# A change to a kernel

A Trainium2 kernel in raw Bass. Each change is traced through the code before it is run; then its result is given, and at the end why.

## The kernel

This version passes the check below.

~~~python
from contextlib import ExitStack
import concourse.bass as bass
from concourse import mybir
ALU = mybir.AluOpType
ACT = mybir.ActivationFunctionType
AX = mybir.AxisListType
F32 = mybir.dt.float32
BF16 = mybir.dt.bfloat16
I32 = mybir.dt.int32
P = 128
EPS = 1e-5
GATE_FLOOR = 0.25
NEG_HUGE = -3.0e38
EULER = 2.718281828459045
def adaln_block(nc, x, a_param, w_in, w_a, rw1, rb1, rw2, rb2, w1, b1, w2, b2, c, wmod, out):
    B, T, D = x.shape
    NH, HB, _ = w_in.shape
    HID = rw1.shape[1]
    NE = rw2.shape[1]
    TOK = B * T
    NT = TOK // P
    GT = 4
    G = GT * P
    NG = TOK // G
    GPB = NG // B
    HC = HID // P
    TOPK = 2
    HALVES = 2
    SL = HALVES * P
    REG = TOK + SL
    ROW = D + 2
    WE = HID + HC
    U = 4
    TILES = (TOPK * TOK + NE * (SL - 1)) // SL
    KT = TOK // SL
    RG = 2
    RB = RG * GT
    NR = NG // RG
    assert D == P and HC == GT and B == 2 and NG == 8 and TILES >= 3 * U
    x_t = x.rearrange("b (n p) d -> p (b n) d", p=P)
    out_t = out.rearrange("b (n p) d -> p (b n) d", p=P)
    with ExitStack() as ctx:
        def sb(name, shape, dt=F32):
            return ctx.enter_context(nc.sbuf_tensor(name, shape, dt))
        def ps(name, shape, dt=F32):
            return ctx.enter_context(nc.psum_tensor(name, shape, dt))
        def sem(name):
            return ctx.enter_context(nc.semaphore(name))
        sorted_rows = nc.dram_tensor("sorted_rows", [NE * REG + SL, ROW], F32)
        expert_out = nc.dram_tensor("expert_out", [TOPK * TOK, D], F32)
        xs = sb("xs", [P, NT, D])
        wx_bd = sb("wx_bd", [P, P])
        wa_bd = sb("wa_bd", [P, P])
        rw1_s = sb("rw1_s", [P, HID])
        rw2_s = sb("rw2_s", [P, HC, NE])
        rb2_s = sb("rb2_s", [1, NE])
        w1_s = sb("w1_s", [P, NE * WE])
        w2_s = sb("w2_s", [P, NE * HC * D])
        wmod_s = sb("wmod_s", [P, 6 * D])
        NSM = B + 1 + HC + NE * HC
        small = sb("small", [NSM, P])
        smallT = sb("smallT", [P, NSM])
        cT = smallT[:, 0:B]
        apar = smallT[:, B:B + 1]
        rb1_s = smallT[:, B + 1:B + 1 + HC]
        b1_c = smallT[:, B + 1 + HC:NSM].rearrange("p (e h) -> p e h", h=HC)
        wx_c = sb("wx_c", [P, HB])
        wa_c = sb("wa_c", [P, HB])
        csil = sb("csil", [P, 3, B])
        csil_b = sb("csil_b", [P, B, P])
        softp = sb("softp", [P, 8])
        modc = sb("modc", [P, 6, B])
        gac = sb("gac", [P, 3, B])
        sbB = sb("sbB", [P, B, D])
        cbB = sb("cbB", [P, B, D])
        gbB = sb("gbB", [P, B, D])
        gbS = sb("gbS", [P, B, D])
        ident = sb("ident", [P, P])
        before = sb("before", [P, P], BF16)
        ones_bf = sb("ones_bf", [P, P], BF16)
        ones_row = sb("ones_row", [1, P])
        half_neg = sb("half_neg", [P, GT])
        euler = sb("euler", [P, RB])
        b2_in = sb("b2_in", [P, NE * D // P])
        b2_r = sb("b2_r", [P, 2, NE * D // P])
        b2_p = sb("b2_p", [P, 3, NE * D // P], BF16)
        b2_s = sb("b2_s", [3, NE * D], BF16)
        st1 = sb("st1", [P, NT, 6])
        mv1 = sb("mv1", [P, NT, 2])
        ve1 = sb("ve1", [P, NT])
        rs1 = sb("rs1", [P, NT])
        st2 = sb("st2", [P, NT, 6])
        mv2 = sb("mv2", [P, NT, 2])
        ve2 = sb("ve2", [P, NT])
        rs2 = sb("rs2", [P, NT])
        xn = sb("xn", [P, 2, GT, D])
        hT = sb("hT", [P, TOK])
        tx = sb("tx", [P, TOK])
        ta = sb("ta", [P, 2, G])
        av = sb("av", [P, TOK])
        qv = sb("qv", [P, TOK])
        yv = hT
        rows = sb("rows", [P, NT, TOPK, ROW])
        h2T = sb("h2T", [P, 2, G])
        hr = [z[:, 0:HC * G].rearrange("p (h t) -> p h t", h=HC) for z in (av, qv)]
        iota_i = sb("iota_i", [P, 256], I32)
        eid = sb("eid", [P, RB, NE])
        eid8 = sb("eid8", [P, RB, NE])
        ereg = sb("ereg", [P, RB, NE])
        lg = sb("lg", [P, RB, NE])
        t1 = sb("t1", [P, RB, NE])
        t2 = sb("t2", [P, RB, NE])
        mk = sb("mk", [P, TOPK, RB, NE])
        best = sb("best", [P, TOPK, RB])
        bidx = sb("bidx", [P, TOPK, RB])
        mboth = sb("mboth", [P, NT, NE], BF16)
        mcum = sb("mcum", [P, NR + 1, NE])
        mcum_b = sb("mcum_b", [P, NR + 1, NE], BF16)
        msum = sb("msum", [P, NE])
        dlt = sb("dlt", [P, 2, RB])
        edl = sb("edl", [P, 2, RB])
        prb = sb("prb", [P, 2, RB])
        slots = sb("slots", [P, RB, NE])
        slotf = sb("slotf", [P, TOPK, NT])
        sloti = sb("sloti", [P, TOPK, NT], I32)
        padr = sb("padr", [P, HALVES, ROW])
        cf = sb("cf", [1, NE])
        kslots = sb("kslots", [1, KT])
        tauf = sb("tauf", [1, TILES])
        cmpk = sb("cmpk", [1, NE, KT])
        te = sb("te", [1, NE])
        sinc = sb("sinc", [1, NE])
        one8 = sb("one8", [1, NE])
        cmpt = sb("cmpt", [1, TILES, NE])
        cmpu = sb("cmpu", [1, TILES, NE])
        tf = sb("tf", [1, 5, TILES])
        tab_row = sb("tab_row", [1, TILES], I32)
        tab_e = sb("tab_e", [1, TILES], I32)
        pad_f = sb("pad_f", [1, NE])
        pad_i = sb("pad_i", [1, NE], I32)
        spare = [0]
        def in_tx(n):
            spare[0] += n
            assert spare[0] <= TOK
            return tx[:, spare[0] - n:spare[0]]
        xr = in_tx(U * HALVES * ROW).rearrange("p (u n r) -> p u n r", u=U, n=HALVES)
        hsT = in_tx(2 * HC * SL).rearrange("p (r h t) -> p r h t", r=2, h=HC)
        yo = in_tx(2 * HALVES * D).rearrange("p (r n d) -> p r n d", r=2, n=HALVES)
        xT = h2T[:, :, 0:SL]
        w1_t = sb("w1_t", [P, 2, WE])
        y01 = av[:, 0:2 * TOPK * G].rearrange("p (r k n d) -> p r k n d", r=2, k=TOPK, d=D)
        fo = qv[:, 0:4 * G].rearrange("p (r k n d) -> p r k n d", r=2, k=2, d=D)
        bank = [ps(f"bank{i}", [P, 512]) for i in range(8)]
        def sems(*names):
            return [sem(n) for n in names]
        s_x = sems(*(f"s_x{g}" for g in range(NG)))
        s_small, s_wmod, s_wc, s_rw, s_w1, s_w2, s_b2in, s_b2s = sems(
            "s_small", "s_wmod", "s_wc", "s_rw", "s_w1", "s_w2", "s_b2in", "s_b2s")
        s_zero, s_ident, s_const, s_wsel, s_wbd, s_turned, s_cols, s_absa, s_ecs, s_esp, s_cs = sems(
            "s_zero", "s_ident", "s_const", "s_wsel", "s_wbd", "s_turned", "s_cols", "s_absa", "s_ecs",
            "s_esp", "s_cs")
        s_modc, s_modb, s_modok, s_softp, s_modrow, s_b2p, s_dve = sems(
            "s_modc", "s_modb", "s_modok", "s_softp", "s_modrow", "s_b2p", "s_dve")
        s_var1, s_rstd1, s_xn, s_xnT, s_hT, s_z, s_ta, s_exp, s_u, s_m, s_y, s_yT = sems(
            "s_var1", "s_rstd1", "s_xn", "s_xnT", "s_hT", "s_z", "s_ta", "s_exp", "s_u", "s_m", "s_y", "s_yT")
        s_res, s_var2, s_rstd2, s_h2, s_h2t, s_h2T, s_dup, s_rl1, s_hr, s_lg, s_lgc, s_mask, s_pos = sems(
            "s_res", "s_var2", "s_rstd2", "s_h2", "s_h2t", "s_h2T", "s_dup", "s_rl1", "s_hr", "s_lg", "s_lgc",
            "s_mask", "s_pos")
        s_dlt, s_edl, s_slot, s_disp, s_cnt, s_tab, s_pad = sems(
            "s_dlt", "s_edl", "s_slot", "s_disp", "s_cnt", "s_tab", "s_pad")
        s_xr = sems(*(f"s_xr{i}" for i in range(U)))
        s_txp, s_xT, s_w1t, s_l1, s_hs, s_l2, s_yo, s_fin = sems(
            "s_txp", "s_xT", "s_w1t", "s_l1", "s_hs", "s_l2", "s_yo", "s_fin")
        s_sc = sems(*(f"s_sc{i}" for i in range(U)))
        s_y01 = sems("s_y01a", "s_y01b")
        s_out = sems("s_outa", "s_outb")
        rows_i = rows[:, :, :, :].bitcast(I32)
        padr_i = padr[:, :, :].bitcast(I32)
        xr_i = xr.bitcast(I32)
        block = ctx.enter_context(nc.Block())
        def cols(g):
            return slice(g * G, (g + 1) * G)
        def tiles(g):
            return slice(g * GT, (g + 1) * GT)
        def blk(r):
            return slice(r * RB, (r + 1) * RB)
        PLAN = [stage.split(":") for stage in """
            ln1s:0 ln1s:1 setup:0 ln1n:0 ln1n:1 mod:0 ln1s:2 mod:1 gate:0 ln1n:2 ln1s:3 mod:2 gate:1 ln1n:3 mod:3
            gate:2 gate:3 late:0 mult:0 mult:1 mult:2 mult:3
            scan:0 scan:1 ln2s:0 scan:2 ln2s:1 scan:3 ln2s:2 ln2n:0 rout:0 ln2s:3 ln2n:1 ln1s:4 ln1s:5 logi:0
            rout:1 ln2n:2 ln1n:4 ln1s:6 ln1n:5 logi:1 ln2n:3 ln1s:7 top:0 mod:4 mod:5 pos:0 disp:0 disp:1
            gate:4 ln1n:6 mod:6 gate:5 ln1n:7 mod:7 gate:6 gate:7 mult:4 mult:5 mult:6 mult:7
            rout:2 scan:4 scan:5 logi:2 ln2s:4 scan:6 rout:3 ln2s:5 scan:7 logi:3 ln2s:6 ln2n:4 top:1 ln2s:7
            ln2n:5 rout:4 pos:1 disp:2 logi:4 rout:5 disp:3 ln2n:6 logi:5 ln2n:7 top:2 rout:6 pos:2 disp:4
            disp:5 logi:6 rout:7 logi:7 top:3 pos:3 disp:6 disp:7""".split()]
        PLAN = [(name, int(n)) for name, n in PLAN]
        def run(stages):
            for name, n in PLAN:
                if name in stages:
                    stages[name](n)
        TURNS = [(name, g) for name, g in PLAN if name in ("ln1n", "scan", "ln2n")]
        READ = {"ln1n": s_hT, "scan": s_res, "ln2n": s_h2T}
        READER = {"ln1n": "ln1n", "scan": "ln2s", "ln2n": "ln2n"}
        for (name, g), later in zip(TURNS, TURNS[2:]):
            assert PLAN.index((READER[name], g)) < PLAN.index(later), (name, g, later)
        def turn_bank(name, g):
            return bank[TURNS.index((name, g)) % 2]
        def wait_turn_bank(pe, name, g):
            n = TURNS.index((name, g))
            if n >= 2:
                before_name, before_g = TURNS[n - 2]
                pe.wait_ge(READ[before_name], before_g + 1)
        LOOPS = (TILES - 3) // U
        def expert_steps(eng, body, last):
            for s in range(U):
                body(s, s)
            with eng.Fori(1, LOOPS) as n:
                for u in range(U):
                    body(n * U + u, u)
            for s in range(LOOPS * U, last):
                body(s, s % U)
        def static(s):
            return isinstance(s, int)
        def rounds(s, u):
            return (s - u) // U + 1
        @block.sync
        def _(sp):
            sp.dma_start(xs[:, tiles(0), :], x_t[:, tiles(0), :]).then_inc(s_x[0], 16)
            sp.dma_start(wmod_s[:, :], wmod).then_inc(s_wmod, 16)
            for g in range(1, GPB):
                sp.dma_start(xs[:, tiles(g), :], x_t[:, tiles(g), :]).then_inc(s_x[g], 16)
            sp.dma_start(rw1_s[:, :], rw1).then_inc(s_rw, 16)
            sp.dma_start(rw2_s[:, :, :], rw2.rearrange("(c p) e -> p c e", p=P)).then_inc(s_rw, 16)
            sp.dma_start(rb2_s[:, :], rb2.rearrange("(a e) -> a e", a=1)).then_inc(s_rw, 16)
            sp.dma_start(b2_in[:, :], b2.rearrange("e (q n) -> (e q) n", q=P // NE)).then_inc(s_b2in, 16)
            for g in range(GPB, NG):
                sp.dma_start(xs[:, tiles(g), :], x_t[:, tiles(g), :]).then_inc(s_x[g], 16)
            for e in range(NE):
                sp.dma_start(w1_s[:, e * WE:e * WE + HID], w1[e]).then_inc(s_w1, 16)
                sp.dma_start(w2_s[:, e * HC * D:(e + 1) * HC * D].rearrange("p (c d) -> p c d", c=HC),
                             w2[e].rearrange("(c p) d -> p c d", p=P)).then_inc(s_w2, 16)
            sp.wait_ge(s_b2p, 1)
            for k in range(3):
                sp.dma_start(b2_s[k:k + 1, :], b2_p[:, k, :]).then_inc(s_b2s, 16)
            def padding(row):
                sp.dma_start(sorted_rows[row, :].rearrange("(n p) r -> p n r", p=P),
                             padr[:, :, :]).then_inc(s_pad, 16)
            sp.wait_ge(s_const, 8)
            padding(slice(NE * REG, NE * REG + SL))
            sp.wait_ge(s_tab, 1)
            for e in range(NE):
                padding(bass.ds(sp.value_load(pad_i[0:1, e:e + 1], min_val=e * REG, max_val=e * REG + TOK), SL))
            sp.wait_ge(s_pad, 16 * (NE + 1))
            sp.wait_ge(s_disp, 16 * TOPK * NT)
            def load(s, u):
                r = sp.value_load(tab_row[0:1, bass.ds(s, 1)], min_val=0, max_val=NE * REG)
                if not (static(s) and s < U):
                    sp.wait_ge(s_sc[u], 16 * HALVES * (rounds(s, u) - 1))
                sp.dma_start(xr[:, u, :, :], sorted_rows[bass.ds(r, SL), :]
                             .rearrange("(n p) r -> p n r", p=P)).then_inc(s_xr[u], 16)
            expert_steps(sp, load, TILES)
            for u in range(U):
                sp.wait_ge(s_sc[u], 16 * HALVES * ((TILES - 1 - u) // U + 1))
            for g in range(NG):
                if g >= 2:
                    sp.wait_ge(s_fin, g - 1)
                for k in range(TOPK):
                    sp.dma_start(y01[:, g % 2, k, :, :],
                                 expert_out[k * TOK + g * G:k * TOK + (g + 1) * G, :]
                                 .rearrange("(n p) d -> p n d", p=P)).then_inc(s_y01[g % 2], 16)
        @block.gpsimd
        def _(pool):
            p = nc.gpsimd
            p.memset(ident[:, :], 0.0).then_inc(s_zero, 1)
            p.memset(half_neg[:, :], -0.5).then_inc(s_const, 1)
            pool.wait_ge(s_zero, 1)
            p.affine_select(out=ident[:, :], in_=ident[:, :], compare_op=ALU.not_equal, fill=1.0,
                            base=0, pattern=[[-1, P]], channel_multiplier=1).then_inc(s_ident, 1)
            pool.wait_ge(s_wc, 32)
            for w_c, w_bd in ((wx_c, wx_bd), (wa_c, wa_bd)):
                blocks = w_bd[:, :].rearrange("p (h e) -> p h e", h=NH)
                ins = p.affine_select(out=blocks, in_=w_c[:, :].unsqueeze(1).to_broadcast([P, NH, HB]),
                                      compare_op=ALU.is_ge, fill=0.0, base=0, pattern=[[-HB, NH], [0, HB]],
                                      channel_multiplier=1)
            ins.then_inc(s_wsel, 1)
            pool.wait_ge(s_wsel, 1)
            for w_bd in (wx_bd, wa_bd):
                blocks = w_bd[:, :].rearrange("p (h e) -> p h e", h=NH)
                ins = p.affine_select(out=blocks, in_=blocks, compare_op=ALU.is_ge, fill=0.0, base=HB - 1,
                                      pattern=[[HB, NH], [0, HB]], channel_multiplier=-1)
            ins.then_inc(s_wbd, 1)
            def rstd1(g):
                pool.wait_ge(s_var1, g + 1)
                p.tensor_tensor(rs1[:, tiles(g)], ve1[:, tiles(g)], half_neg[:, :], ALU.pow).then_inc(s_rstd1, 1)
            def constants(_):
                p.memset(before[:, :], 1.0).then_inc(s_zero, 1)
                pool.wait_ge(s_zero, 2)
                p.affine_select(out=before[:, :], in_=before[:, :], compare_op=ALU.is_gt, fill=0.0,
                                base=0, pattern=[[1, P]], channel_multiplier=-1).then_inc(s_const, 1)
                p.memset(ones_bf[:, :], 1.0).then_inc(s_const, 1)
                p.memset(ones_row[:, :], 1.0).then_inc(s_const, 1)
                p.memset(euler[:, :], EULER).then_inc(s_const, 1)
                p.iota(iota_i[:, 0:RB * NE], pattern=[[0, RB], [1, NE]], base=0, channel_multiplier=0)
                p.iota(iota_i[0:1, 64:64 + KT], pattern=[[SL, KT]], base=0, channel_multiplier=0)
                p.iota(iota_i[0:1, 128:128 + TILES], pattern=[[1, TILES]], base=0,
                       channel_multiplier=0).then_inc(s_const, 1)
                for k in range(TOPK):
                    ins = p.iota(rows_i[:, :, k, D + 1], pattern=[[P, NT]], base=k * TOK, channel_multiplier=1)
                ins.then_inc(s_const, 1)
                p.memset(padr[:, :, :], 0.0).then_inc(s_zero, 1)
                pool.wait_ge(s_zero, 3)
                p.iota(padr_i[:, :, D + 1], pattern=[[P, HALVES]], base=TOPK * TOK,
                       channel_multiplier=1).then_inc(s_const, 1)
            def rstd2(g):
                pool.wait_ge(s_var2, g + 1)
                p.tensor_tensor(rs2[:, tiles(g)], ve2[:, tiles(g)], half_neg[:, :], ALU.pow).then_inc(s_rstd2, 1)
            def exp_delta(r):
                pool.wait_ge(s_dlt, r + 1)
                p.tensor_tensor(edl[:, r % 2, :], euler[:, :], dlt[:, r % 2, :], ALU.pow).then_inc(s_edl, 1)
            def dispatch(g):
                pool.wait_ge(s_slot, g // RG + 1)
                pool.wait_ge(s_dup, g + 1)
                for t in range(g * GT, (g + 1) * GT):
                    for k in range(TOPK):
                        p.indirect_dma_start(
                            sorted_rows[:, :], bass.IndirectOffsetOnAxis(ap=sloti[:, k, t:t + 1], axis=0),
                            rows[:, t, k, :], None).then_inc(s_disp, 16)
            run({"ln1s": rstd1, "late": constants, "ln2s": rstd2, "top": exp_delta, "disp": dispatch})
            last_row = pool.to_reg(TOPK * TOK - 1)
            for s in range(TILES):
                for n in range(HALVES):
                    pool.wait_ge(s_yo, HALVES * s + n + 1)
                    p.indirect_dma_start(
                        expert_out[:, :], bass.IndirectOffsetOnAxis(ap=xr_i[:, s % U, n, D + 1:D + 2], axis=0),
                        yo[:, s % 2, n, :], None, bounds_check=last_row, oob_is_err=False).then_inc(s_sc[s % U], 16)
        @block.scalar
        def _(act):
            act.dma_start(small[0:B, :], c).then_inc(s_small, 16)
            act.dma_start(small[B:B + 1, :], a_param.rearrange("(a p) -> a p", a=1)).then_inc(s_small, 16)
            act.dma_start(small[B + 1:B + 1 + HC, :], rb1.rearrange("(h p) -> h p", p=P)).then_inc(s_small, 16)
            act.dma_start(small[B + 1 + HC:NSM, :], b1.rearrange("e (h p) -> (e h) p", p=P)).then_inc(s_small, 16)
            act.dma_start(wx_c[:, :], w_in.rearrange("h d e -> (h d) e")).then_inc(s_wc, 16)
            act.dma_start(wa_c[:, :], w_a.rearrange("h d e -> (h d) e")).then_inc(s_wc, 16)
            act.wait_ge(s_cols, 1)
            nc.scalar.activation(csil[:, 0, :], cT, ACT.Exp, scale=-1.0).then_inc(s_ecs, 1)
            act.wait_ge(s_absa, 1)
            nc.scalar.activation(softp[:, 1:2], softp[:, 0:1], ACT.Exp, scale=-1.0).then_inc(s_esp, 1)
            def modulate(g):
                act.wait_ge(s_xnT, g + 1)
                if g == 0:
                    act.wait_ge(s_modok, 1)
                b = g // GPB
                nc.scalar.activation(hT[:, cols(g)], turn_bank("ln1n", g)[:, :], ACT.Identity,
                                     bias=modc[:, 0, b:b + 1], scale=gac[:, 0, b:b + 1]).then_inc(s_hT, 1)
            def gates(g):
                act.wait_ge(s_z, g + 1)
                nc.scalar.activation(tx[:, cols(g)], bank[2][:, :], ACT.Tanh, scale=0.5)
                nc.scalar.activation(ta[:, g % 2, :], bank[3][:, :], ACT.Tanh, scale=0.5).then_inc(s_ta, 1)
            def decay(g):
                if g == 0:
                    act.wait_ge(s_softp, 1)
                act.wait_ge(s_ta, g + 1)
                nc.scalar.activation(av[:, cols(g)], ta[:, g % 2, :], ACT.Exp, bias=softp[:, 6:7],
                                     scale=softp[:, 6:7])
                nc.scalar.activation(qv[:, cols(g)], ta[:, g % 2, :], ACT.Exp, bias=softp[:, 7:8],
                                     scale=softp[:, 7:8]).then_inc(s_exp, 1)
            def multiplier(g):
                act.wait_ge(s_u, g + 1)
                nc.scalar.activation(qv[:, cols(g)], qv[:, cols(g)], ACT.Sqrt, bias=gac[:, 2, 0:1],
                                     scale=-0.25).then_inc(s_m, 1)
            def router_copy(g):
                act.wait_ge(s_h2t, g + 1)
                if g >= 2:
                    act.wait_ge(s_rl1, HC * (g - 1))
                nc.scalar.copy(h2T[:, g % 2, :], turn_bank("ln2n", g)[:, :]).then_inc(s_h2T, 1)
                nc.scalar.copy(rows[:, tiles(g), 1, 0:D], rows[:, tiles(g), 0, 0:D]).then_inc(s_dup, 1)
            def router_silu(g):
                if g >= 2:
                    act.wait_ge(s_lg, g - 1)
                for h in range(HC):
                    act.wait_ge(s_rl1, HC * g + h + 1)
                    nc.scalar.activation(hr[g % 2][:, h, :], bank[4 + h % 2][:, :], ACT.Silu,
                                         bias=rb1_s[:, h:h + 1]).then_inc(s_hr, 1)
            def gates_and_decay(g):
                gates(g)
                decay(g)
            run({"ln1n": modulate, "gate": gates_and_decay, "mult": multiplier, "ln2n": router_copy,
                 "rout": router_silu})
            def hidden(s, u):
                for q in range(2):
                    act.wait_ge(s_l1, 2 * s + q + 1)
                    if q == 0 and not (static(s) and s < 2):
                        act.wait_ge(s_l2, 2 * (s - 1))
                    for h in (2 * q, 2 * q + 1):
                        ins = nc.scalar.activation(
                            hsT[:, u % 2, h, :], bank[2 + 2 * (u % 2) + q][:, (h % 2) * SL:(h % 2 + 1) * SL],
                            ACT.Silu, bias=w1_t[:, u % 2, HID + h:HID + h + 1])
                    ins.then_inc(s_hs, 1)
            expert_steps(act, hidden, TILES)
            for g in range(NG):
                act.wait_ge(s_fin, g + 1)
                act.dma_start(out_t[:, tiles(g), :], fo[:, g % 2, 1, :, :]).then_inc(s_out[g % 2], 16)
            for i in range(2):
                act.wait_ge(s_out[i], 16 * (NG // 2))
        @block.vector
        def _(dve):
            chain = [0]
            def link(ins):
                chain[0] += 1
                ins.then_inc(s_dve, 1)
                dve.wait_ge(s_dve, chain[0])
            v = nc.vector
            def stats(st, mv, ve, g, done):
                for t in range(g * GT, (g + 1) * GT):
                    ins = v.bn_stats(st[:, t, :], xs[:, t, :])
                link(ins)
                for t in range(g * GT, (g + 1) * GT):
                    ins = v.bn_aggr(mv[:, t, :], st[:, t, :])
                link(ins)
                v.tensor_scalar(ve[:, tiles(g)], mv[:, tiles(g), 1], EPS, None, ALU.add).then_inc(done, 1)
            def ln1_stats(g):
                dve.wait_ge(s_x[g], 16)
                stats(st1, mv1, ve1, g, s_var1)
            def ln1_norm(g):
                dve.wait_ge(s_rstd1, g + 1)
                if g >= 2:
                    dve.wait_ge(s_xnT, g - 1)
                for j in range(GT):
                    t = g * GT + j
                    ins = v.tensor_scalar(xn[:, g % 2, j, :], xs[:, t, :], mv1[:, t, 0:1], rs1[:, t:t + 1],
                                          ALU.subtract, ALU.mult)
                ins.then_inc(s_xn, 1)
            def setup(_):
                dve.wait_ge(s_turned, 1)
                v.tensor_copy(smallT[:, :], bank[7][:, 0:NSM]).then_inc(s_cols, 1)
                dve.wait_ge(s_cols, 1)
                v.scalar_tensor_tensor(softp[:, 0:1], apar, -1.0, apar, ALU.mult, ALU.max).then_inc(s_absa, 1)
                dve.wait_ge(s_ecs, 1)
                link(v.tensor_scalar(csil[:, 1, :], csil[:, 0, :], 1.0, None, ALU.add))
                link(v.reciprocal(csil[:, 2, :], csil[:, 1, :]))
                link(v.tensor_tensor(csil[:, 0, :], cT, csil[:, 2, :], ALU.mult))
                v.tensor_copy(csil_b[:, :, :], csil[:, 0, :].unsqueeze(2).to_broadcast([P, B, P])).then_inc(s_cs, 1)
                dve.wait_ge(s_modc, 1)
                link(v.tensor_copy(modc[:, :, :], bank[6][:, 0:6 * B].rearrange("p (i b) -> p i b", b=B)))
                v.memset(gac[:, 2, :], 0.25)
                v.tensor_scalar(gac[:, 0, :], modc[:, 1, :], 1.0, None, ALU.add).then_inc(s_modok, 1)
            def softplus():
                dve.wait_ge(s_esp, 1)
                link(v.tensor_scalar(softp[:, 2:3], softp[:, 1:2], 2.0, None, ALU.add))
                link(v.reciprocal(softp[:, 3:4], softp[:, 2:3]))
                link(v.tensor_tensor(softp[:, 2:3], softp[:, 1:2], softp[:, 3:4], ALU.mult))
                link(v.tensor_tensor(softp[:, 3:4], softp[:, 2:3], softp[:, 2:3], ALU.mult))
                link(v.tensor_scalar(softp[:, 4:5], softp[:, 3:4], 1 / 17, 1 / 15, ALU.mult, ALU.add))
                for k in range(13, 0, -2):
                    link(v.tensor_scalar(softp[:, 4:5], softp[:, 4:5], softp[:, 3:4], 1 / k, ALU.mult, ALU.add))
                link(v.tensor_scalar(softp[:, 5:6], apar, 0.0, 0.5, ALU.max, ALU.mult))
                link(v.tensor_scalar(softp[:, 4:5], softp[:, 4:5], softp[:, 2:3], softp[:, 5:6], ALU.mult, ALU.add))
                v.tensor_scalar(softp[:, 6:7], softp[:, 4:5], -8.0, None, ALU.mult)
                v.tensor_scalar(softp[:, 7:8], softp[:, 4:5], -16.0, None, ALU.mult).then_inc(s_softp, 1)
            def inputs_u(g):
                dve.wait_ge(s_exp, g + 1)
                v.tensor_scalar(qv[:, cols(g)], qv[:, cols(g)], 1.0, None, ALU.min).then_inc(s_u, 1)
                v.scalar_tensor_tensor(tx[:, cols(g)], tx[:, cols(g)], 1.0, hT[:, cols(g)],
                                       ALU.add, ALU.mult)
            def scan(g):
                b = g // GPB
                dve.wait_ge(s_m, g + 1)
                link(v.scalar_tensor_tensor(tx[:, cols(g)], tx[:, cols(g)], gac[:, 1, b:b + 1], qv[:, cols(g)],
                                            ALU.mult, ALU.mult))
                if g % GPB:
                    dve.wait_ge(s_y, g)
                init = 0.0 if g % GPB == 0 else yv[:, g * G - 1:g * G]
                v.tensor_tensor_scan(yv[:, cols(g)], av[:, cols(g)], tx[:, cols(g)], init,
                                     ALU.mult, ALU.add).then_inc(s_y, 1)
            def residual(g):
                dve.wait_ge(s_yT, g + 1)
                v.tensor_tensor(xs[:, tiles(g), :], turn_bank("scan", g)[:, :].rearrange("p (n d) -> p n d", d=D),
                                xs[:, tiles(g), :], ALU.add).then_inc(s_res, 1)
                dve.wait_ge(s_res, g + 1)
            def ln2_norm(g):
                b = g // GPB
                dve.wait_ge(s_rstd2, g + 1)
                for j in range(GT):
                    t = g * GT + j
                    ins = v.scalar_tensor_tensor(rows[:, t, 0, 0:D], xs[:, t, :], mv2[:, t, 0:1], cbB[:, b, :],
                                                 ALU.subtract, ALU.mult)
                link(ins)
                for j in range(GT):
                    t = g * GT + j
                    ins = v.scalar_tensor_tensor(rows[:, t, 0, 0:D], rows[:, t, 0, 0:D], rs2[:, t:t + 1],
                                                 sbB[:, b, :], ALU.mult, ALU.add)
                ins.then_inc(s_h2, 1)
            def top2(r):
                dve.wait_ge(s_lg, RG * (r + 1))
                v.tensor_copy(lg[:, :, :], bank[6][:, 0:RB * NE].rearrange("p (j e) -> p j e", e=NE)).then_inc(s_lgc, 1)
                dve.wait_ge(s_lgc, r + 1)
                for k in range(TOPK):
                    link(v.tensor_reduce(best[:, k, :], lg[:, :, :], AX.X, ALU.max))
                    link(v.tensor_tensor(t1[:, :, :], lg[:, :, :],
                                         best[:, k, :].unsqueeze(2).to_broadcast([P, RB, NE]), ALU.is_ge))
                    link(v.scalar_tensor_tensor(t2[:, :, :], t1[:, :, :], -float(NE), eid8[:, :, :],
                                                ALU.mult, ALU.add))
                    link(v.tensor_reduce(bidx[:, k, :], t2[:, :, :], AX.X, ALU.min))
                    link(v.tensor_tensor(mk[:, k, :, :], eid[:, :, :],
                                         bidx[:, k, :].unsqueeze(2).to_broadcast([P, RB, NE]), ALU.is_equal))
                    if k == 0:
                        link(v.scalar_tensor_tensor(lg[:, :, :], mk[:, 0, :, :], NEG_HUGE, lg[:, :, :],
                                                    ALU.mult, ALU.add))
                v.tensor_tensor(dlt[:, r % 2, :], best[:, 1, :], best[:, 0, :], ALU.subtract).then_inc(s_dlt, 1)
                link(v.tensor_tensor(mboth[:, blk(r), :], mk[:, 0, :, :], mk[:, 1, :, :], ALU.add))
                link(v.tensor_reduce(msum[:, :], mboth[:, blk(r), :].rearrange("p j e -> p e j"), AX.X, ALU.add))
                link(v.tensor_tensor(mcum[:, r + 1, :], mcum[:, r, :], msum[:, :], ALU.add))
                v.tensor_copy(mcum_b[:, r + 1, :], mcum[:, r + 1, :]).then_inc(s_mask, 1)
            def place(r):
                dve.wait_ge(s_edl, r + 1)
                link(v.tensor_scalar(prb[:, 0, :], edl[:, r % 2, :], 1.0, None, ALU.add))
                link(v.reciprocal(prb[:, 1, :], prb[:, 0, :]))
                v.tensor_copy(rows[:, blk(r), 0, D], prb[:, 1, :])
                v.tensor_tensor(rows[:, blk(r), 1, D], edl[:, r % 2, :], prb[:, 1, :], ALU.mult)
                dve.wait_ge(s_pos, r + 1)
                link(v.tensor_tensor(slots[:, :, :], bank[7][:, 0:RB * NE].rearrange("p (j e) -> p j e", e=NE),
                                     ereg[:, :, :], ALU.add))
                v.tensor_tensor(t1[:, :, :], slots[:, :, :], mk[:, 0, :, :], ALU.mult)
                link(v.tensor_tensor(t2[:, :, :], slots[:, :, :], mk[:, 1, :, :], ALU.mult))
                v.tensor_reduce(slotf[:, 0, blk(r)], t1[:, :, :], AX.X, ALU.add)
                link(v.tensor_reduce(slotf[:, 1, blk(r)], t2[:, :, :], AX.X, ALU.add))
                v.tensor_copy(sloti[:, :, blk(r)], slotf[:, :, blk(r)]).then_inc(s_slot, 1)
            def late(_):
                link(v.tensor_scalar(gac[:, 1, :], modc[:, 2, :], 0.0, 2.0, ALU.is_ge, ALU.mult))
                link(v.scalar_tensor_tensor(modc[:, 2, :], modc[:, 2, :], -1.0, modc[:, 2, :], ALU.mult, ALU.max))
                link(v.tensor_scalar(modc[:, 2, :], modc[:, 2, :], GATE_FLOOR, None, ALU.max))
                link(v.scalar_tensor_tensor(gac[:, 1, :], gac[:, 1, :], -1.0, modc[:, 2, :], ALU.add, ALU.mult))
                dve.wait_ge(s_modb, 1)
                for b in range(B):
                    m = bank[4 + b]
                    v.tensor_copy(sbB[:, b, :], m[:, 0:D])
                    v.tensor_scalar(cbB[:, b, :], m[:, D:2 * D], 1.0, None, ALU.add)
                    v.tensor_scalar(gbS[:, b, :], m[:, 2 * D:3 * D], 0.0, 2.0, ALU.is_ge, ALU.mult)
                    ins = v.tensor_copy(gbB[:, b, :], m[:, 2 * D:3 * D])
                ins.then_inc(s_modrow, 1)
                dve.wait_ge(s_modrow, 1)
                link(v.scalar_tensor_tensor(gbB[:, :, :], gbB[:, :, :], -1.0, gbB[:, :, :], ALU.mult, ALU.max))
                link(v.tensor_scalar(gbB[:, :, :], gbB[:, :, :], GATE_FLOOR, None, ALU.max))
                link(v.scalar_tensor_tensor(gbB[:, :, :], gbS[:, :, :], -1.0, gbB[:, :, :], ALU.add, ALU.mult))
                dve.wait_ge(s_b2in, 16)
                link(v.tensor_copy(b2_p[:, 0, :], b2_in[:, :]))
                link(v.tensor_tensor(b2_r[:, 0, :], b2_in[:, :], b2_p[:, 0, :], ALU.subtract))
                link(v.tensor_copy(b2_p[:, 1, :], b2_r[:, 0, :]))
                link(v.tensor_tensor(b2_r[:, 1, :], b2_r[:, 0, :], b2_p[:, 1, :], ALU.subtract))
                v.tensor_copy(b2_p[:, 2, :], b2_r[:, 1, :]).then_inc(s_b2p, 1)
                v.tensor_copy(w1_s[:, :].rearrange("p (e w) -> p e w", e=NE)[:, :, HID:WE], b1_c)
                constants()
            def constants():
                dve.wait_ge(s_const, 6)
                v.tensor_copy(eid[:, :, :], iota_i[:, 0:RB * NE].rearrange("p (j e) -> p j e", e=NE))
                v.tensor_copy(kslots[:, :], iota_i[0:1, 64:64 + KT])
                v.tensor_copy(tauf[:, :], iota_i[0:1, 128:128 + TILES])
                v.memset(mcum[:, 0, :], 0.0)
                v.memset(mcum_b[:, 0, :], 0.0)
                link(v.memset(one8[:, :], 1.0))
                v.tensor_scalar(eid8[:, :, :], eid[:, :, :], float(NE), None, ALU.add)
                link(v.tensor_scalar(ereg[:, :, :], eid[:, :, :], float(REG), None, ALU.mult))
            def gated_inputs(g):
                if g == 0:
                    softplus()
                inputs_u(g)
            def residual_stats(g):
                residual(g)
                stats(st2, mv2, ve2, g, s_var2)
            run({"ln1s": ln1_stats, "setup": setup, "ln1n": ln1_norm, "gate": gated_inputs, "late": late,
                 "scan": scan, "ln2s": residual_stats, "ln2n": ln2_norm, "top": top2, "pos": place})
            dve.wait_ge(s_cnt, 1)
            link(v.tensor_copy(cf[:, :], bank[7][0:1, 0:NE]))
            link(v.tensor_tensor(cmpk[:, :, :], cf[:, :].unsqueeze(2).to_broadcast([1, NE, KT]),
                                 kslots[:, :].unsqueeze(1).to_broadcast([1, NE, KT]), ALU.is_gt))
            link(v.tensor_reduce(te[:, :], cmpk[:, :, :], AX.X, ALU.add))
            link(v.tensor_tensor_scan(sinc[:, :], one8[:, :], te[:, :], 0.0, ALU.mult, ALU.add))
            link(v.tensor_tensor(cmpt[:, :, :], tauf[:, :].unsqueeze(2).to_broadcast([1, TILES, NE]),
                                 sinc[:, :].unsqueeze(1).to_broadcast([1, TILES, NE]), ALU.is_ge))
            link(v.tensor_tensor(cmpu[:, :, :], cmpt[:, :, :],
                                 te[:, :].unsqueeze(1).to_broadcast([1, TILES, NE]), ALU.mult))
            link(v.tensor_reduce(tf[:, 0, :], cmpt[:, :, :], AX.X, ALU.add))
            link(v.tensor_reduce(tf[:, 1, :], cmpu[:, :, :], AX.X, ALU.add))
            link(v.tensor_tensor(tf[:, 2, :], tauf[:, :], tf[:, 1, :], ALU.subtract))
            link(v.tensor_scalar(tf[:, 3, :], tf[:, 0, :], float(REG), None, ALU.mult))
            link(v.scalar_tensor_tensor(tf[:, 4, :], tf[:, 2, :], float(SL), tf[:, 3, :], ALU.mult, ALU.add))
            v.tensor_scalar(tab_row[:, :], tf[:, 4, :], float(NE * REG), None, ALU.min)
            v.tensor_scalar(tab_e[:, :], tf[:, 0, :], float(NE - 1), None, ALU.min)
            link(v.tensor_tensor(pad_f[:, :], cf[:, :], ereg[0:1, 0, :], ALU.add))
            v.tensor_copy(pad_i[:, :], pad_f[:, :]).then_inc(s_tab, 1)
            def prepare(s, u, e):
                dve.wait_ge(s_txp, s + 1)
                if not (static(s) and s < 2):
                    dve.wait_ge(s_l1, 2 * (s - 1))
                    dve.wait_ge(s_hs, 2 * (s - 1))
                v.tensor_copy(xT[:, u % 2, :], bank[u % 2][:, 0:SL]).then_inc(s_xT, 1)
                v.tensor_copy(w1_t[:, u % 2, :], w1_s[:, bass.ds(e * WE, WE)]).then_inc(s_w1t, 1)
            def scale_y(s, u):
                for n in range(HALVES):
                    dve.wait_ge(s_l2, HALVES * s + n + 1)
                    if n == 0 and not (static(s) and s < 2):
                        dve.wait_ge(s_sc[(u - 2) % U], 16 * HALVES * rounds(s - 2, (u - 2) % U))
                    v.tensor_scalar(yo[:, u % 2, n, :], bank[6 + n][:, 0:D], xr[:, u, n, D:D + 1], None,
                                    ALU.mult).then_inc(s_yo, 1)
            def expert_of(s):
                return dve.value_load(tab_e[0:1, bass.ds(s, 1)], min_val=0, max_val=NE - 1)
            def step(s, u):
                if not static(s) or s >= 1:
                    scale_y(s - 1, (u - 1) % U)
                if not static(s) or s + 1 < TILES:
                    prepare(s + 1, (u + 1) % U, expert_of(s + 1))
            dve.wait_ge(s_w1, 16 * NE)
            dve.wait_ge(s_tab, 1)
            prepare(0, 0, expert_of(0))
            expert_steps(dve, step, TILES + 1)
            for g in range(NG):
                b = g // GPB
                dve.wait_ge(s_y01[g % 2], 32 * (g // 2 + 1))
                if g >= 2:
                    dve.wait_ge(s_out[g % 2], 16 * (g // 2))
                f0 = fo[:, g % 2, 0, :, :]
                link(v.tensor_tensor(f0, y01[:, g % 2, 0, :, :], y01[:, g % 2, 1, :, :], ALU.add))
                link(v.tensor_tensor(f0, f0, gbB[:, b, :].unsqueeze(1).to_broadcast([P, GT, D]), ALU.mult))
                v.tensor_tensor(fo[:, g % 2, 1, :, :], f0, xs[:, tiles(g), :], ALU.add).then_inc(s_fin, 1)
        @block.tensor
        def _(pe):
            t = nc.tensor
            def transpose_group(dst, src):
                for j in range(GT):
                    ins = t.transpose(dst[:, j * P:(j + 1) * P], src(j), ident[:, :])
                return ins
            def modulation(_):
                pe.wait_ge(s_ident, 1)
                pe.wait_ge(s_small, 64)
                t.transpose(bank[7][:, 0:NSM], small[:, :], ident[0:NSM, 0:NSM]).then_inc(s_turned, 1)
                pe.wait_ge(s_cs, 1)
                pe.wait_ge(s_wmod, 16)
                for i in range(6):
                    ins = t.matmul(bank[6][:, i * B:(i + 1) * B], wmod_s[:, i * D:(i + 1) * D], csil[:, 0, :],
                                   start=True, stop=True)
                ins.then_inc(s_modc, 1)
                for b in range(B):
                    ins = t.matmul(bank[4 + b][:, 0:3 * D], csil_b[:, b, :], wmod_s[:, 3 * D:6 * D],
                                   start=True, stop=True)
                ins.then_inc(s_modb, 1)
            def xn_transpose(g):
                pe.wait_ge(s_xn, g + 1)
                wait_turn_bank(pe, "ln1n", g)
                transpose_group(turn_bank("ln1n", g), lambda j: xn[:, g % 2, j, :]).then_inc(s_xnT, 1)
            def gate_products(g):
                if g == 0:
                    pe.wait_ge(s_wbd, 1)
                pe.wait_ge(s_hT, g + 1)
                if g >= 1:
                    pe.wait_ge(s_ta, g)
                t.matmul(bank[2][:, :], wx_bd[:, :], hT[:, cols(g)], start=True, stop=True)
                t.matmul(bank[3][:, :], wa_bd[:, :], hT[:, cols(g)], start=True, stop=True).then_inc(s_z, 1)
            def y_transpose(g):
                pe.wait_ge(s_y, g + 1)
                wait_turn_bank(pe, "scan", g)
                transpose_group(turn_bank("scan", g),
                                lambda j: yv[:, g * G + j * P:g * G + (j + 1) * P]).then_inc(s_yT, 1)
            def h2_transpose(g):
                pe.wait_ge(s_h2, g + 1)
                wait_turn_bank(pe, "ln2n", g)
                transpose_group(turn_bank("ln2n", g), lambda j: rows[:, g * GT + j, 0, 0:D]).then_inc(s_h2t, 1)
            def router(g):
                if g == 0:
                    pe.wait_ge(s_rw, 48)
                    pe.wait_ge(s_modrow, 1)
                pe.wait_ge(s_h2T, g + 1)
                for h in range(HC):
                    n = HC * g + h
                    if n >= 2:
                        pe.wait_ge(s_hr, n - 1)
                    t.matmul(bank[4 + h % 2][:, :], rw1_s[:, h * P:(h + 1) * P], h2T[:, g % 2, :],
                             start=True, stop=True).then_inc(s_rl1, 1)
            def logits(g):
                pe.wait_ge(s_hr, HC * (g + 1))
                if g == 0:
                    pe.wait_ge(s_const, 6)
                if g >= RG and g % RG == 0:
                    pe.wait_ge(s_lgc, g // RG)
                for j in range(GT):
                    n = (g % RG) * GT + j
                    o = bank[6][:, n * NE:(n + 1) * NE]
                    for h in range(HC):
                        t.matmul(o, hr[g % 2][:, h, j * P:(j + 1) * P], rw2_s[:, h, :], start=(h == 0), stop=False)
                    ins = t.matmul(o, ones_row[:, :], rb2_s[:, :], start=False, stop=True)
                ins.then_inc(s_lg, 1)
            def positions(r):
                pe.wait_ge(s_mask, r + 1)
                if r >= 1:
                    pe.wait_ge(s_slot, r)
                for j in range(RB):
                    o = bank[7][:, j * NE:(j + 1) * NE]
                    t.matmul(o, ones_bf[:, :], mcum_b[:, r, :], start=True, stop=False)
                    for i in range(j):
                        t.matmul(o, ones_bf[:, :], mboth[:, r * RB + i, :], start=False, stop=False)
                    ins = t.matmul(o, before[:, :], mboth[:, r * RB + j, :], start=False, stop=True)
                ins.then_inc(s_pos, 1)
            run({"setup": modulation, "ln1n": xn_transpose, "mod": gate_products, "scan": y_transpose,
                 "ln2n": h2_transpose, "rout": router, "logi": logits, "pos": positions})
            pe.wait_ge(s_slot, NR)
            t.matmul(bank[7][:, 0:NE], ones_bf[:, :], mcum_b[:, NR, :], start=True, stop=True).then_inc(s_cnt, 1)
            pe.wait_ge(s_w2, 16 * NE)
            pe.wait_ge(s_b2s, 16 * 3)
            pe.wait_ge(s_tab, 1)
            def turn_x(s, u):
                pe.wait_ge(s_xr[u], 16 * rounds(s, u))
                if not (static(s) and s < 2):
                    pe.wait_ge(s_xT, s - 1)
                for n in range(HALVES):
                    ins = t.transpose(bank[u % 2][:, n * P:(n + 1) * P], xr[:, u, n, 0:D], ident[:, :])
                ins.then_inc(s_txp, 1)
            def layer1(s, u):
                pe.wait_ge(s_w1t, s + 1)
                for h in range(HC):
                    if h % 2 == 0 and not (static(s) and s < 2):
                        pe.wait_ge(s_hs, 2 * (s - 2) + h // 2 + 1)
                    ins = t.matmul(bank[2 + 2 * (u % 2) + h // 2][:, (h % 2) * SL:(h % 2 + 1) * SL],
                                   w1_t[:, u % 2, h * P:(h + 1) * P], xT[:, u % 2, :], start=True, stop=True)
                    if h % 2:
                        ins.then_inc(s_l1, 1)
            def layer2(s, u, e):
                pe.wait_ge(s_hs, 2 * (s + 1))
                for n in range(HALVES):
                    if not (static(s) and s < 1):
                        pe.wait_ge(s_yo, HALVES * (s - 1) + n + 1)
                    o = bank[6 + n][:, 0:D]
                    for h in range(HC):
                        t.matmul(o, hsT[:, u % 2, h, n * P:(n + 1) * P], w2_s[:, bass.ds(e * (HC * D) + h * D, D)],
                                 start=(h == 0), stop=False)
                    t.matmul(o, ones_bf[0:3, :], b2_s[:, bass.ds(e * D, D)], start=False, stop=True).then_inc(s_l2, 1)
            def expert_of(s):
                return pe.value_load(tab_e[0:1, bass.ds(s, 1)], min_val=0, max_val=NE - 1)
            turn_x(0, 0)
            def step(s, u):
                if not static(s) or s + 1 < TILES:
                    turn_x(s + 1, (u + 1) % U)
                if not static(s) or s < TILES:
                    layer1(s, u)
                if not static(s) or s >= 1:
                    layer2(s - 1, (u - 1) % U, expert_of(s - 1))
            expert_steps(pe, step, TILES + 1)
_INS = ['L0_attn_x', 'L0_attn_a_param', 'L0_attn_w_in', 'L0_attn_w_a', 'L0_ffn_rw1', 'L0_ffn_rb1', 'L0_ffn_rw2',
        'L0_ffn_rb2', 'L0_ffn_w1', 'L0_ffn_b1', 'L0_ffn_w2', 'L0_ffn_b2', 'L0_c', 'L0_wmod']
_OUTS = [((2, 2048, 128), 'float32')]
def kernel(**inputs):
    import numpy as _np
    import concourse.bacc as _bacc
    from concourse import mybir as _mybir
    from concourse.bass_utils import run_bass_kernel_spmd as _run
    nc = _bacc.Bacc("TRN2", target_bir_lowering=False, num_devices=1)
    arrays, args = {}, []
    for name in _INS:
        a = _np.ascontiguousarray(inputs[name])
        arrays[f"in_{name}_dram"] = a
        args.append(nc.dram_tensor(f"in_{name}_dram", a.shape, _mybir.dt.from_np(a.dtype), kind="ExternalInput").ap())
    for i, (shape, dtype) in enumerate(_OUTS):
        dt = _mybir.dt.from_np(_np.dtype(dtype))
        args.append(nc.dram_tensor(f"out_{i}_dram", shape, dt, kind="ExternalOutput").ap())
    adaln_block(nc, *args)
    r = _run(nc, [arrays], core_ids=[0])
    got = tuple(r.results[0][f"out_{i}_dram"] for i in range(len(_OUTS)))
    return got[0]
~~~

## The check

Each version is built for the chip and then run in the instruction-level simulator with its race detector on. The run must end, and the outputs must be finite and agree with the reference within bounds. A version can fail by a data race, a semaphore race, a deadlock, NaN or inf, wrong values, a read of memory that it has not written, or a refusal by the build. The simulator fills memory that was never written with NaN and refuses most reads of bytes that still belong to an earlier tile.

## Change 1, to the kernel above

~~~diff
--- before.py
+++ after.py
@@ -25,7 +25,7 @@
     GPB = NG // B
     HC = HID // P
     TOPK = 2
-    HALVES = 2
+    HALVES = 1
     SL = HALVES * P
     REG = TOK + SL
     ROW = D + 2
@@ -390,7 +390,7 @@
                 for q in range(2):
                     act.wait_ge(s_l1, 2 * s + q + 1)
                     if q == 0 and not (static(s) and s < 2):
-                        act.wait_ge(s_l2, 2 * (s - 1))
+                        act.wait_ge(s_l2, HALVES * (s - 1))
                     for h in (2 * q, 2 * q + 1):
                         ins = nc.scalar.activation(
                             hsT[:, u % 2, h, :], bank[2 + 2 * (u % 2) + q][:, (h % 2) * SL:(h % 2 + 1) * SL],
@@ -605,10 +605,10 @@
             def expert_of(s):
                 return dve.value_load(tab_e[0:1, bass.ds(s, 1)], min_val=0, max_val=NE - 1)
             def step(s, u):
+                if not static(s) or s + 1 < TILES:
+                    prepare(s + 1, (u + 1) % U, expert_of(s + 1))
                 if not static(s) or s >= 1:
                     scale_y(s - 1, (u - 1) % U)
-                if not static(s) or s + 1 < TILES:
-                    prepare(s + 1, (u + 1) % U, expert_of(s + 1))
             dve.wait_ge(s_w1, 16 * NE)
             dve.wait_ge(s_tab, 1)
             prepare(0, 0, expert_of(0))
~~~

### Trace

1. Hunks in order.
   - Hunk 1: `HALVES` 2→1. Hence `SL` 256→128, `REG` 4352→4224, `KT` 16→32, `TILES` 39→71, `LOOPS` 9→17. It resizes `sorted_rows`, `padr`, `xr`, `hsT`, `yo`, `xT`, the table tiles, and the increments per step on `s_yo`, `s_l2`, `s_sc`.
   - Hunk 2: the ACT wait on `s_l2` in `hidden` becomes `HALVES * (s - 1)`.
   - Hunk 3: the DVE `step` runs `prepare(s + 1)` ahead of `scale_y(s - 1)`.

2. Shapes. `in_tx` takes 4·130=520, 2·4·128=1024 and 2·128=256, together 1800 ≤ 4096. The iota ranges are 64..95 and 128..198, disjoint and inside 256. `cmpk`, `cmpt` and `cmpu` grow by about 2.5 KiB, `tf` and the small rows by under 1 KiB; the large tiles (`xs`, four of 16 KiB, `rows`, `w1_s`, `w2_s`) bring the total to roughly 185 KiB, well below the 208 KiB or so that the Trainium skill's page "SBUF — State Buffer" leaves usable.

3. Are 71 tiles enough? The sum of ceil(c_e/128) is at most (8192+8·127)/128, floor 71. `kslots` holds 0..3968, so `te` is ceil(c/128) for c up to 4096. Surplus entries have `tf[0]`=8, so the minimum sends them to row `NE * REG`, which `padding(slice(NE * REG, NE * REG + SL))` wrote. Each expert's 128 pad rows start at its count and cover the ragged last tile. Padding indices begin at 8192, above `last_row`, so the scatter drops them. The `padr` iota with pattern `[[P, 1]]` fills the single half, and `s_const` still reaches 8.

4. Loop coverage. Static trips are 0..3, the loop gives s=4..67, and the tail gives 68,69,70 (71 too where last is `TILES + 1`). DVE step 70 skips prepare; step 71 does `scale_y(70)`. The largest dynamic table index is 68, inside 71. Final `s_sc` waits ask for 18,18,18,17 rounds of 16; tiles 68, 69, 70 land on u=0,1,2, so the counts agree.

5. `s_l2` in `hidden`: does the new threshold protect `hsT`? `layer2` now increments once a tile. Hidden(5) writes `hsT[1]`, last read by layer2(3), and asks for 4, meaning tiles 0..3. Exact. An unscaled 8 would have blocked; hunk 2 matches the new count.

6. Does the reorder deadlock? At DVE step 1, prepare(2) needs `s_txp`≥3, `s_l1`≥2, `s_hs`≥2. PE step 1 begins with turn_x(2), which needs `s_xT`≥1 from prepare(0). Hidden(0) has no `s_l2` wait. Then scale_y(0) needs layer2(0), which follows layer1(1); layer1(1) needs `s_w1t`≥2 from prepare(1) in step 0. Both proceed.

7. Middle trip, s=10. Prepare(11) needs turn_x(11), layer1(9) and hidden(9). Turn_x(11) follows layer2(8), whose `s_yo`≥8 is scale_y(7), done in DVE step 8. Load(11) needs scatter 7, also fed by scale_y(7). Hidden(9) needs `s_l2`≥8, layer2(7), from PE step 8. Nothing depends on scale_y(9), which is the operation now placed later. At s=70 only scale_y(69) remains, then scale_y(70). No cycle appears.

8. Did prepare lean on the old order? It writes `xT[0]` and `w1_t[0]` for even tiles: prepare(10) waits `s_l1`≥18 (layer1(8) done reading) and `s_hs`≥18 (bias reads of hidden(8) done). It reads `bank[0]` after `s_txp`≥11, and turn_x(12) waits `s_xT`≥11 before overwriting. All explicit, no reliance on scale_y.

9. With one half, `bank[6]` alone carries layer 2. Layer2(10) waits `s_yo`≥10, so scale_y(9) has finished reading; scale_y(10) waits `s_l2`≥11. Can accumulation bits be disturbed? The group is the bank's only open one and starts with `start=(h == 0)`. In layer 1, two single-matmul regions share a bank; the second start clears bits, not data, as "PSUM — Partial Sum Buffer" says, and ACT reads after both.

10. Reuse of `yo` and `xr`. Scale_y(9) waits `s_sc[3]`≥16·2, which scatters 3 and 7 supply, so `yo[1]` is free. Load(13) waits `s_sc[1]`≥48: scatters 1,5,9 done, so the gate and index columns are finished with. Scatter 13 cannot exist yet, so no later increments fill that count; the full 16 marks landing, as "DMA: Bandwidth & Descriptors" states. Output loads still wait for every scatter.

11. The fault search ends empty. The riskiest new access is prepare overwriting `w1_t` early, closed by `dve.wait_ge(s_hs, 2 * (s - 1))` together with the `s_l1` wait. Arithmetic is unchanged except for tile grouping. The version is expected to pass.

Verdict before the run: it passes the check (chance of passing: 91 in 100).

### Result

The version passed the check.

## Why change 1 passed

A near version deadlocked:

~~~text
DeadlockException: Deadlock detected!
simulate(): machine quiescent with 10 timeline(s) still parked — deadlock:
  Core 0: ACT waits for PE, PE waits for ACT.
  The program has branches, so an instruction said to be still to come may never run.
  Core 0: ACT is stuck at I-1059 (Activation, kernel.py:395): s_l2 (Sem175) is 3 and must be >= 4. PE I-3135 (Matmult, kernel.py:734) would add 1, but comes 10 instructions after I-3100, where PE is stuck; 7 more instructions would add to it.
[cut]
~~~

From that version to this one:

~~~diff
--- before.py
+++ after.py
@@ -391,5 +391,5 @@
                     act.wait_ge(s_l1, 2 * s + q + 1)
                     if q == 0 and not (static(s) and s < 2):
-                        act.wait_ge(s_l2, 2 * (s - 1))
+                        act.wait_ge(s_l2, HALVES * (s - 1))
                     for h in (2 * q, 2 * q + 1):
                         ins = nc.scalar.activation(
~~~

The easiest place to break was ACT's wait on PE before it rewrites `hsT`. With `HALVES = 1`, `layer2` runs one pass of `for n in range(HALVES)`, so `s_l2` rises by one per tile. `hidden` needs only layer2(s-2), the last reader of `hsT[:, u % 2]`. `act.wait_ge(s_l2, HALVES * (s - 1))` asks for s-1 increments, tiles 0 to s-2. This rule comes from the code.

The near version differs only in `2 * (s - 1)`. Hidden(2) then asks for 2, layer2(0) and layer2(1), and passes. Hidden(3) asks for 4, which needs layer2(3); but layer2(3) waits `pe.wait_ge(s_hs, 2 * (s + 1))`, 8, which hidden(3) supplies. The message agrees: "s_l2 (Sem175) is 3 and must be >= 4", with PE I-3135 due to add 1 but behind I-3100. That I-3100 is this `s_hs` wait is likely, as the message does not name it. Before the change two increments per tile made `2 * (s - 1)` right.

The reorder adds no cycle: prepare(s+1) needs layer1(s-1), hidden(s-1) and turn_x(s+1), and that chain reaches back through layer2(s-2) to scale_y(s-3), never to scale_y(s-1). `s_txp`, `s_l1` and `s_hs` still guard `xT` and `w1_t`.

The trace in hindsight. Step 5 decided it: one increment a tile, 4 for hidden(5), and "An unscaled 8 would have blocked". The near run confirms this earlier, at hidden(3) with 4.

Step 2, "the small rows by under 1 KiB": `tf` grows 640 bytes, `tauf`, `tab_row` and `tab_e` 128 each, `kslots` 64, so 1088 bytes. Its total is low as well: with eight experts the printed shapes add up to about 192 KiB, not 185, which still fits under 208.

Step 7, "Nothing depends on scale_y(9)": layer2(10) does, through `s_yo` ≥ 10, as step 9 says; what holds is that prepare(11)'s prerequisites do not.

Steps 1 to 4 take eight experts (71 tiles rest on it); that input shape is not printed. The pass settles the space, coverage and reorder doubts in the simulator for the inputs drawn; no run on a chip is shown.

To carry over. When a change alters how many times a loop increments a semaphore per step, recompute every wait on that semaphore that uses a literal multiple, and follow the first trips to see whether the threshold demands an increment that the waiter itself must enable.
